# A change to a kernel

A Trainium2 kernel in Tile. Each change is traced through the code before it is run; then its result is given, and at the end why.

## The inputs

From the reference program:

~~~python
kernel_name = 'mk_flamingo_gated_d4_seqx_r4_4b5ea9'
~~~

The reference program's inputs, by name, type and shape:

~~~text
x: float32 [4, 512, 256]
ctx_1024: float32 [4, 64, 256]
mask_BxS_ff1: float32 [4, 512]
mask_BxS2_ik0: int32 [4, 64]
g_xattn: float32 [4]
g_ffn: float32 [4]
L0_xattn_Wf: float32 [256, 256]
L0_xattn_Wh: float32 [256, 256]
L0_xattn_b_att: float32 [256]
L0_xattn_v: float32 [256]
L0_xattn_W_ih0: float32 [1024, 512]
L0_xattn_W_hh0: float32 [1024, 256]
L0_xattn_b_ih0: float32 [1024]
L0_xattn_b_hh0: float32 [1024]
L0_xattn_W_ih1: float32 [1024, 256]
L0_xattn_W_hh1: float32 [1024, 256]
L0_xattn_b_ih1: float32 [1024]
L0_xattn_b_hh1: float32 [1024]
L0_ffn_w1: float32 [8, 256, 1024]
L0_ffn_b1: float32 [8, 1024]
L0_ffn_w2: float32 [8, 1024, 256]
L0_ffn_b2: float32 [8, 256]
L0_ffn_wr: float32 [256, 8]
L0_ffn_br: float32 [8]
L1_xattn_Wq_c: float32 [256, 256]
L1_xattn_bq_c: float32 [256]
L1_xattn_Wk_s: float32 [256, 256]
L1_xattn_bk_s: float32 [256]
L1_xattn_Wv_s: float32 [256, 256]
L1_xattn_bv_s: float32 [256]
L1_xattn_Wq_s: float32 [256, 256]
L1_xattn_bq_s: float32 [256]
L1_xattn_Wk_c: float32 [256, 256]
L1_xattn_bk_c: float32 [256]
L1_xattn_Wv_c: float32 [256, 256]
L1_xattn_bv_c: float32 [256]
L1_xattn_Wg: float32 [256, 512]
L1_xattn_bg: float32 [256]
L1_ffn_router_w: float32 [256, 8]
L1_ffn_w1: float32 [8, 256, 512]
L1_ffn_w3: float32 [8, 256, 512]
L1_ffn_w2: float32 [8, 512, 256]
L2_xattn_Ws: float32 [256, 256]
L2_xattn_W: float32 [256, 256]
L2_xattn_w: float32 [256, 1]
L2_xattn_b: float32 [1, 256]
L2_xattn_Wcw: float32 [1, 256]
L2_xattn_bcw: float32 [1]
L2_xattn_Wcb: float32 [1, 256]
L2_xattn_bcb: float32 [1]
L2_ffn_Wr: float32 [256, 8]
L2_ffn_br: float32 [8]
L2_ffn_W1: float32 [8, 256, 1024]
L2_ffn_b1: float32 [8, 1024]
L2_ffn_W2: float32 [8, 1024, 256]
L2_ffn_b2: float32 [8, 256]
L3_xattn_Wq: float32 [1024, 256]
L3_xattn_Wk: float32 [1024, 256]
L3_xattn_Wv: float32 [1024, 256]
L3_xattn_Wo: float32 [256, 1024]
L3_xattn_bo: float32 [256]
L3_ffn_rhs: float32 [256, 256]
~~~

## The kernel

This version passes the check below. Parts that the changes do not touch are left out, as marked.

~~~python
from collections import deque
from contextlib import ExitStack
import numpy as np
import concourse.bass as bass
import concourse.tile as tile
from concourse import bass_isa, mybir
from concourse._compat import with_exitstack
from concourse.bass import ds, ts
from concourse.masks import make_identity
FP = mybir.dt.float32
BF = mybir.dt.bfloat16
I32 = mybir.dt.int32
# ... lines 13 to 16 left out
P = 128
NB, S, D = 4, 512, 256
SC = 64
NT = NB * S
NJ = NT // P
TPB = S // P
NBLK = S // P
KD = D // P
NE = 8
# ... lines 26 to 28 left out
class Net:
    def __init__(self, ctx, tc, a):
        self.tc, self.nc, self.a = tc, tc.nc, a
        nc = self.nc
        keep = ctx.enter_context(tc.tile_pool(name="keep", bufs=1))
        self.keep = keep
        self.xtok = keep.tile([P, NJ, D], FP, name="xtok")
        xv = a["x"].rearrange("(j p) d -> p j d", p=P)
        for b in range(NB):
            nc.sync.dma_start(self.xtok[:, ts(b, TPB), :], xv[:, ts(b, TPB), :])
        self.ident = keep.tile([P, P], FP, name="ident")
        make_identity(nc, self.ident)
        self.eps = keep.tile([P, 1], FP, name="eps")
        nc.vector.memset(self.eps, 1e-5)
        graw = keep.tile([P, 2, 4], FP, name="graw")
        nc.sync.dma_start(graw[:, 0, :], a["g_xattn"].partition_broadcast(P))
        nc.sync.dma_start(graw[:, 1, :], a["g_ffn"].partition_broadcast(P))
        self.gate = keep.tile([P, 2, 4], FP, name="gate")
        nc.scalar.activation(self.gate, graw, AF.Tanh)
        self.before = keep.tile([P, NE, NE], FP, name="before")
        nc.gpsimd.memset(self.before, 1.0)
        nc.gpsimd.affine_select(
            out=self.before, in_=self.before, compare_op=ALU.is_gt, fill=0.0, base=0,
            pattern=[[1, NE], [-1, NE]], channel_multiplier=0,
        )
        self.weights = ctx.enter_context(tc.tile_pool(name="weights", bufs=2))
        self.ready = {part: deque() for part in ("up", "down")}
        order = [
            (layer, e) for layer in range(3) for _ in range(NBLK if layer == 0 else NB)
            for e in range(NE)
        ]
        self.coming = {part: deque(order) for part in ("up", "down")}
    def context(self):
        nc = self.nc
        self.ctxT = self.keep.tile([P, KD, NB * SC], FP, name="ctxT")
        with self.tc.tile_pool(name="ctxp", bufs=1) as pool, self.tc.tile_pool(
            name="ctxps", bufs=2, space=PSUM
# ... lines 66 to 73 left out
    def fetch(self, part=None):
        nc, a = self.nc, self.a
        for part in (part,) if part else ("up", "down"):
# ... lines 77 to 80 left out
                w = self.weights.tile([P, F_MOE[layer] // P, D], FP, name=f"down_{layer}_{e}", tag="down")
                nc.sync.dma_start(w, a[f"L{layer}_w2"][e])
            else:
                w = self.weights.tile([P, 2048], FP, name=f"up_{layer}_{e}", tag="up")
# ... lines 85 to 91 left out
            self.ready[part].append((layer, e, w))
    def take(self, part, layer, e):
        got = self.ready[part].popleft()
        assert got[:2] == (layer, e)
        return got[2]
# ... lines 97 to 105 left out
class Later:
    ENGINES = ("PE", "ACT", "DVE", "POOL", "SP")
    LAG = {"PE": 0, "ACT": 1, "DVE": 1, "POOL": 2, "SP": 4}
    def __init__(self, net):
        self.net = net
        self.queue = {e: deque() for e in self.ENGINES}
        self.soon = {e: deque() for e in self.ENGINES}
        self.step = self.place = 0
        self.lag = True
        self.taken = {}
        self.table = None
    def add(self, engine, fn, after=(), cost=1.0, soon=False, takes=None, frees=None):
        task = {
            "fn": fn, "after": [t for t in after if t], "cost": cost, "at": None, "on": engine,
# ... lines 120 to 123 left out
        (self.soon if soon else self.queue)[engine].append(task)
        return task
    def ready(self, task):
        taken = self.taken.get(task["takes"], ())
        for t in (*task["after"], *(taken[0]["end"] for _ in taken[1:2])):
            if t["at"] is None:
# ... lines 130 to 136 left out
    def fill(self, engine, budget):
        self.place += 1
        done = 0
        while True:
            q = next((q for q in (self.soon[engine], self.queue[engine]) if q and self.ready(q[0])), None)
            if q is None or (q[0]["cost"] > budget + 1e-6):
                return done
            task = q.popleft()
            for ins in task["fn"]() or ():
                if ins is not None:
                    self.net.tc.keep_in_program_order(ins)
# ... lines 148 to 158 left out
def lstm(net):
    tc, nc, a = net.tc, net.nc, net.a
    with ExitStack() as st:
        big = st.enter_context(tc.tile_pool(name="l_big", bufs=1))
# ... lines 163 to 177 left out
        with tc.tile_pool(name="l_set", bufs=1) as pool, tc.tile_pool(
            name="l_setps", bufs=2, space=PSUM
        ) as psp:
# ... lines 181 to 249 left out
            nc.scalar.activation(rstd, mv[:, :, 1], AF.Sqrt, bias=net.eps)
            nc.vector.reciprocal(rstd, rstd)
        ctx = dict(
            one=st.enter_context(tc.tile_pool(name="l_one", bufs=1)),
            two=st.enter_context(tc.tile_pool(name="l_two", bufs=2)),
            step=st.enter_context(tc.tile_pool(name="l_step", bufs=2)),
            ps=st.enter_context(tc.tile_pool(name="l_ps", bufs=1, space=PSUM)),
            up=st.enter_context(tc.tile_pool(name="l_up", bufs=2, space=PSUM)),
            down=st.enter_context(tc.tile_pool(name="l_down", bufs=2, space=PSUM)),
        )
        recurrence(net, w, ctx)
def recurrence(net, w, pools):
# ... lines 262 to 265 left out
    ps = {
        "a": psp.tile([P, 64], FP, name="psa"),
        "f": psp.tile([P, 256], FP, name="psf"),
        "r": [psp.tile([P, SC], FP, name=f"psr{p}") for p in range(2)],
# ... lines 270 to 282 left out
    for t in range(S):
# ... lines 284 to 346 left out
def gates_of_x(net, out, ge, t):
    sel = net.ident.rearrange("p (b t) -> p b t", b=NB)[:, :, t % 32]
    for q in range(4):
        net.tc.keep_in_program_order(net.nc.tensor.matmul(
# ... lines 351 to 365 left out
def block_tasks(net, later, w, m, pools, i, hb, cb):
    nc = net.nc
    one, two, up, down = pools["one"], pools["two"], pools["up"], pools["down"]
# ... lines 369 to 371 left out
    for gc in range(8):
# ... lines 373 to 385 left out
        def act(gc=gc, cell=cell):
            if gc == 0:
                box["g"] = two.tile([P, 8, 512], FP, name="g2", tag="h")
            yield nc.scalar.activation(
                box["g"][:, gc, :], cell["ps"], AF.Tanh, bias=w["b1"][:, gc : gc + 1],
                scale=0.5 if gc // 2 == 2 else 0.25,
            )
        acts.append(add("ACT", act, [last, w.get("_last6")], frees=head))
# ... lines 394 to 401 left out
    def act(c):
        g = box["g"]
        yield nc.scalar.activation(g[:, 4 + c], g[:, c], AF.Tanh, scale=0.25)
# ... lines 405 to 407 left out
    hs = [add("POOL", lambda c=c: cell_state(c), acts) for c in range(2)]
    hs = [add("ACT", lambda c=c: act(c), [hs[c]]) for c in range(2)]
    hs = [add("POOL", lambda c=c: hid(c), [hs[c]]) for c in range(2)]
    sums = []
    for b in range(NB):
# ... lines 413 to 432 left out
        t = add("PE", turn, hs, takes="up")
        add("DVE", lambda put=put: put(0), [t], 0.7)
        p1 = add("DVE", lambda put=put: put(1), [t], 0.7, frees=t)
        sums.append(add("DVE", total, [p1]))
    def root():
        box["rs"] = two.tile([P, NB], FP, name="rs")
        later.table = "sqrt"
        yield nc.scalar.activation(box["rs"], box["mv"][:, :, 1], AF.Sqrt, bias=net.eps)
# ... lines 441 to 443 left out
    for b in range(NB):
# ... lines 445 to 461 left out
        outs.append(add("ACT", out, [t], frees=t))
# ... lines 463 to 471 left out
    def tile(name, *shape):
        box[name] = two.tile([P, *shape], FP, name=f"r_{name}")
        return box[name]
    v, N4 = nc.vector, (NB, NE)
    steps = [
# ... lines 477 to 481 left out
        lambda: v.tensor_tensor(tile("same", *N4, NE), bc(box["e"], 2, NE), bc(box["e"], 3, NE), ALU.is_equal),
        lambda: v.tensor_mul(box["same"], box["same"], bc(net.before, 1, NB)),
# ... lines 484 to 489 left out
        lambda: v.tensor_mul(tile("comb", *N4), box["two"], bc(box["den"], 2, NE)),
        lambda: v.tensor_scalar_mul(box["comb"], box["comb"], net.gate[:, 1, 0:1]),
# ... lines 492 to 506 left out
    comb = last
# ... lines 508 to 521 left out
    def first(e, ex):
        gs = []
        for f in range(8):
# ... lines 525 to 534 left out
            def act(f=f, cell=cell):
# ... lines 536 to 538 left out
                yield nc.scalar.activation(
                    ex["h"][:, f, :], cell["ps"], AF.Gelu, bias=m["b1"][:, e, f : f + 1]
                )
            gs.append(([lambda h=h, k=k, part=part: part(h, k) for h in range(2) for k in range(KD)], act))
        return gs
    def second(e, ex):
        gs = []
        for b in range(NB):
            cell = {}
            def part(f, b=b, cell=cell):
                if "down" not in ex:
                    ex["down"] = net.take("down", 0, e)
                if not cell:
                    cell["ps"] = down.tile([P, D], FP, name="ps_down", tag="down")
                yield nc.tensor.matmul(
                    cell["ps"], lhsT=ex["h"][:, f, ts(b, P)], rhs=ex["down"][:, f, :],
                    start=f == 0, stop=f == 7,
                )
            def put(b=b, cell=cell):
                xj = net.xtok[:, b * TPB + i, :]
                yield nc.vector.scalar_tensor_tensor(
                    xj, cell["ps"], box["comb"][:, b, e : e + 1], xj, ALU.mult, ALU.add
                )
            gs.append(([lambda f=f, part=part: part(f) for f in range(8)], put))
        return gs
# ... lines 564 to 566 left out
    for ph in range(NE + 1):
        ups = first(ph, exs[ph]) if ph < NE else []
        dns = second(ph - 1, exs[ph - 1]) if ph else []
# ... lines 570 to 572 left out
        while todo_u or todo_d:
            for _ in range(2):
                if todo_u:
                    f, g = todo_u.pop(0)
                    first_one = f is g[0][0]
# ... lines 578 to 582 left out
                    if f is g[0][-1]:
# ... lines 584 to 587 left out
            for _ in range(2):
                if todo_d:
                    f, g = todo_d.pop(0)
                    first_one = f is g[0][0]
# ... lines 592 to 596 left out
                    if f is g[0][-1]:
# ... lines 598 to 607 left out
def lstm_step(net, sp, ps, w, later, ge, t, h, hnew, cnew, ga, ganext):
    nc = net.nc
    pin = net.tc.keep_in_program_order
# ... lines 611 to 630 left out
    pin(nc.scalar.activation(e[:, 0], e[:, 0], AF.Tanh))
    for c in range(2):
        pin(nc.scalar.activation(e[:, 1, c], e[:, 1, c], AF.Tanh))
# ... lines 634 to 647 left out
    for p in range(2):
        pin(nc.vector.tensor_reduce(stat[:, p, 0:1], ps["r"][p], AX.X, ALU.max, negate=True))
        pin(nc.scalar.activation(
            al[:, p], ps["r"][p], AF.Exp, bias=stat[:, p, 0:1], accum_out=stat[:, p, 1:2]
# ... lines 652 to 669 left out
    if t + 1 < S:
        gates_of_x(net, psf, ge, t + 1)
    pin(nc.scalar.activation(
        ga[:, 0:4].rearrange("p g c b -> p (g c) b"), gt[:, :, 0:NB], AF.Tanh, scale=0.5
    ))
    u = sp.tile([P, 2, 2, NB], FP, name="u")
    pin(nc.vector.scalar_tensor_tensor(
        u.rearrange("p g c b -> p g (c b)"), ga[:, 0:2].rearrange("p g c b -> p g (c b)"), 1.0,
        ga.rearrange("p (s x) c b -> p s x (c b)", x=2)[:, 1:3, 0], ALU.add, ALU.mult,
    ))
    pin(nc.vector.scalar_tensor_tensor(ganext[:, 4], u[:, 1], 0.5, u[:, 0], ALU.mult, ALU.add))
    tcn = sp.tile([P, 2, NB], FP, name="tcn")
    pin(nc.scalar.activation(tcn, ganext[:, 4], AF.Tanh, scale=0.5))
    if later.table:
        pin(nc.scalar.activation(w["spare"][0:1, 0:1], w["spare"][0:1, 1:2], AF.Exp))
        later.table = None
    pin(nc.vector.scalar_tensor_tensor(hnew, ga[:, 3], 1.0, tcn, ALU.add, ALU.mult))
    pin(nc.gpsimd.tensor_copy(cnew, ganext[:, 4]))
    later.fill("POOL", 1)
    later.fill("SP", 4)
def weave(main, side, ratio):
    due = 0.0
    for _ in main:
        due += ratio
        while due >= 1:
            due -= 1
            next(side, None)
    for _ in side:
        pass
def run(pieces):
    for _ in pieces:
        pass
# ... lines 702 to 711 stand in the diff
        self.down = ctx.enter_context(tc.tile_pool(name="t_down", bufs=2, space=PSUM))
        self.side = ctx.enter_context(tc.tile_pool(name="t_side", bufs=2, space=PSUM))
        self.acc = ctx.enter_context(tc.tile_pool(name="t_acc", bufs=1, space=PSUM))
    def ps(self, *shape):
# ... lines 716 to 722 stand in the diff
        nc.vector.bn_stats(stats[:, i, :], net.xtok[:, b * TPB + i, :])
        nc.vector.bn_aggr(mv[:, i, :], stats[:, i, :])
    rstd = pool.tile([P, TPB], FP, name="ln_rstd")
    nc.scalar.activation(rstd, mv[:, :, 1], AF.Sqrt, bias=net.eps)
    nc.vector.reciprocal(rstd, rstd)
    yield
    xn = out["xn"] = pool.tile([P, TPB, D], FP, name="xn")
    for i in range(TPB):
        nc.vector.tensor_scalar(
            xn[:, i, :], net.xtok[:, b * TPB + i, :], mv[:, i, 0:1], rstd[:, i : i + 1],
            ALU.subtract, ALU.mult,
        )
    yield
    if turned:
        xT = out["xT"] = pool.tile([P, KD, S], FP, name="xT", bufs=3)
        for k in range(KD):
            ps = t.ps(P, TPB, P)
            for i in range(TPB):
                nc.tensor.transpose(ps[:, i, :], xn[:, i, ts(k, P)], net.ident)
            src = ps.rearrange("p i t -> p (i t)")
            if k:
                nc.scalar.copy(xT[:, k, :], src)
            else:
                nc.vector.tensor_copy(xT[:, k, :], src)
            yield
def load_router(net, layer, pool):
    nc, a = net.nc, net.a
    m = {"wr": pool.tile([P, KD, NE], FP, name=f"wr{layer}")}
    nc.sync.dma_start(m["wr"], a[f"L{layer}_wr"])
    if layer == 2:
        for n, shape in (("br", [P, NE]), ("b1", [P, NE, F_MOE[2] // P]), ("b2", [NE, D])):
            m[n] = pool.tile(shape, FP, name=f"m2_{n}")
            src = a[f"L2_{n}"]
            nc.sync.dma_start(m[n], src.partition_broadcast(P) if n == "br" else src)
# ... lines 757 to 763 stand in the diff
    lg = pool.tile([P, TPB, NE], FP, name="lg")
    if layer == 1:
        nc.vector.tensor_copy(lg, ps)
    else:
        nc.vector.tensor_add(lg, ps, bc(m["br"], 1, TPB))
    yield
    mx = pool.tile([P, TPB], FP, name="mx")
    nc.vector.tensor_reduce(mx, lg, AX.X, ALU.max)
    pr = pool.tile([P, TPB, NE], FP, name="pr")
    nc.vector.tensor_sub(pr, lg, bc(mx, 2, NE))
    nc.scalar.activation(pr, pr, AF.Exp)
    yield
    den = pool.tile([P, TPB], FP, name="den")
    if layer == 2:
        nc.vector.tensor_reduce(den, pr, AX.X, ALU.add)
        nc.vector.reciprocal(den, den)
        nc.vector.tensor_mul(pr, pr, bc(den, 2, NE))
    key = lg if layer == 1 else pr
    over = pool.tile([P, TPB, NE, NE], FP, name="over")
    same = pool.tile([P, TPB, NE, NE], FP, name="same")
    nc.vector.tensor_tensor(over, bc(key, 2, NE), bc(key, 3, NE), ALU.is_gt)
    nc.vector.tensor_tensor(same, bc(key, 2, NE), bc(key, 3, NE), ALU.is_equal)
    nc.vector.tensor_mul(same, same, bc(net.before, 1, TPB))
    nc.vector.tensor_add(over, over, same)
    rank = pool.tile([P, TPB, NE], FP, name="rank")
    nc.vector.tensor_reduce(rank, over, AX.X, ALU.add)
    yield
    comb = out["comb"] = pool.tile([P, TPB, NE], FP, name="comb")
    if layer == 2:
        nc.vector.tensor_mul(over, over, bc(pr, 2, NE))
        nc.vector.tensor_reduce(comb, over, AX.X, ALU.add)
        nc.vector.tensor_add(comb, comb, pr)
        nc.vector.tensor_single_scalar(comb, comb, 0.8, ALU.is_lt)
        nc.vector.tensor_single_scalar(rank, rank, 0.5, ALU.is_lt)
        nc.vector.tensor_max(comb, comb, rank)
        nc.vector.tensor_mul(comb, comb, pr)
    else:
        two = pool.tile([P, TPB, NE], FP, name="two")
        nc.vector.scalar_tensor_tensor(two, rank, 1.5, pr, ALU.is_lt, ALU.mult)
        nc.vector.tensor_reduce(den, two, AX.X, ALU.add)
        nc.vector.reciprocal(den, den)
        nc.vector.tensor_mul(comb, two, bc(den, 2, NE))
    if layer == 1:
        nc.vector.tensor_scalar(comb, comb, net.gate[:, 1, 1:2], 0.5, ALU.mult, ALU.mult)
    else:
        nc.vector.tensor_scalar_mul(comb, comb, net.gate[:, 1, layer : layer + 1])
# ... lines 810 to 816 stand in the diff
        ps = t.ps(NE, TPB, P)
        for i in range(TPB):
            nc.tensor.transpose(ps[:, i, :], out["comb"][:, i, :], net.ident)
        combT = pool.tile([NE, S], FP, name="combT")
        nc.scalar.copy(combT, ps.rearrange("p i t -> p (i t)"))
        yield
        for h in range(2):
            ps = t.ps(P, 2, D)
            for i in range(2):
                mm(nc, ps[:, i, :], [(combT[:, ts(2 * h + i, P)], m["b2"])])
            xj = net.xtok[:, b * TPB + 2 * h : b * TPB + 2 * h + 2, :]
            nc.vector.tensor_add(xj, xj, ps)
# ... lines 829 to 835 stand in the diff
        up, down = net.take("up", layer, e), net.take("down", layer, e)
        h = t.moe_pool.tile([P, nfc, S], FP, name=f"h{layer}", tag="h")
        for f in range(nfc):
            ps = t.up.tile([P, S], FP, name="ps_up", tag="up")
            if layer == 1:
                mm(nc, ps, ((up[:, 0, k, ts(f, P)], xs[k]) for k in range(KD)))
                pu = t.up.tile([P, S], FP, name="ps_up3", tag="up")
                mm(nc, pu, ((up[:, 1, k, ts(f, P)], xs[k]) for k in range(KD)))
                nc.scalar.activation(h[:, f, :], ps, AF.Tanh, scale=0.5)
                nc.vector.scalar_tensor_tensor(h[:, f, :], h[:, f, :], 1.0, ps, ALU.add, ALU.mult)
                nc.vector.tensor_mul(h[:, f, :], h[:, f, :], pu)
            else:
                mm(nc, ps, ((up[:, k, ts(f, P)], xs[k]) for k in range(KD)))
                nc.scalar.activation(h[:, f, :], ps, AF.Relu, bias=m["b1"][:, e, f : f + 1])
            yield
        net.fetch("up")
        for i in range(TPB):
            j = b * TPB + i
            ps = t.down.tile([P, D], FP, name="ps_down", tag="down")
            mm(nc, ps, ((h[:, f, ts(i, P)], down[:, f, :]) for f in range(nfc)))
            nc.vector.scalar_tensor_tensor(
                net.xtok[:, j, :], ps, got["comb"][:, i, e : e + 1], net.xtok[:, j, :],
                ALU.mult, ALU.add,
            )
            yield
        net.fetch("down")
def load_l1(net, pool):
    nc, a = net.nc, net.a
    w = {}
    for n in ("wqc", "wks", "wvs", "wqs", "wkc", "wvc"):
        w[n] = pool.tile([P, KD, D], FP, name=f"l1_{n}")
        nc.sync.dma_start(w[n], a[f"L1_{n}"])
    w["wg"] = pool.tile([P, 2 * KD, D], FP, name="l1_wg")
    nc.sync.dma_start(w["wg"], a["L1_wg"])
    w["b"] = pool.tile([P, 7, 2], FP, name="l1_b")
    nc.sync.dma_start(w["b"], a["L1_b"])
    w["interp"] = pool.tile([SC, S], FP, name="l1_interp")
    nc.sync.dma_start(w["interp"], a["interp"])
    return w
# ... lines 875 to 881 stand in the diff
        w[f"{n}T"] = pool.tile([P, 2, NB * SC], FP, name=f"{n}T")
        for oc in range(2):
            ps = t.ps(P, NB * SC)
            mm(nc, ps, ((w[f"w{n}"][:, k, ts(oc, P)], net.ctxT[:, k, :]) for k in range(KD)))
            nc.vector.tensor_scalar_add(w[f"{n}T"][:, oc, :], ps, w["b"][:, BIAS[n], oc : oc + 1])
    w["vs"] = pool.tile([SC, NB, D], FP, name="vs")
    for b in range(NB):
        ps = t.ps(SC, D)
        mm(nc, ps, ((net.ctxT[:, k, ts(b, SC)], w["wvs"][:, k, :]) for k in range(KD)))
# ... lines 891 to 897 stand in the diff
    yield from norm(t, b, got)
    xs = [got["xT"][:, k, :] for k in range(KD)]
    qcT = pool.tile([P, 2, S], FP, name="qcT")
    kcT = pool.tile([P, 2, S], FP, name="kcT")
    for dst, n in ((qcT, "qc"), (kcT, "kc")):
        for oc in range(2):
            ps = t.ps(P, S)
            mm(nc, ps, ((w[f"w{n}"][:, k, ts(oc, P)], xs[k]) for k in range(KD)))
            nc.scalar.activation(dst[:, oc, :], ps, AF.Identity, bias=b_of(n, oc))
            yield
    vc = pool.tile([P, TPB, D], FP, name="vc")
    for h in range(2):
        ps = t.ps(P, 2, D)
        for i in range(2):
            mm(nc, ps[:, i, :], (
                (xs[k][:, ts(2 * h + i, P)], w["wvc"][:, k, :]) for k in range(KD)
            ))
        nc.vector.tensor_copy(vc[:, ts(h, 2), :], ps)
        yield
    ps = t.ps(P, TPB, SC)
    for i in range(TPB):
        mm(nc, ps[:, i, :], (
            (qcT[:, oc, ts(i, P)], w["ksT"][:, oc, ts(b, SC)]) for oc in range(2)
        ))
    m1 = pool.tile([P, TPB], FP, name="m1")
    nc.vector.tensor_reduce(m1, ps, AX.X, ALU.max)
    a1 = pool.tile([P, TPB, SC], FP, name="a1")
    nc.vector.tensor_sub(a1, ps, bc(m1, 2, SC))
    nc.scalar.activation(a1, a1, AF.Exp, scale=1.0 / 16)
    yield
    ps = t.ps(SC, S)
    mm(nc, ps, ((w["qsT"][:, oc, ts(b, SC)], kcT[:, oc, :]) for oc in range(2)))
    m2 = pool.tile([SC, 3], FP, name="m2")
    nc.vector.tensor_reduce(m2[:, 0:1], ps, AX.X, ALU.max)
    nc.vector.tensor_scalar_mul(m2[:, 0:1], m2[:, 0:1], -1.0 / 16)
    a2 = pool.tile([SC, S], FP, name="a2")
    nc.scalar.activation(a2, ps, AF.Exp, bias=m2[:, 0:1], scale=1.0 / 16, accum_out=m2[:, 1:2])
    yield
    nc.vector.tensor_reduce(m1, a1, AX.X, ALU.add)
    nc.vector.reciprocal(m1, m1)
    nc.vector.tensor_mul(a1, a1, bc(m1, 2, SC))
    nc.vector.reciprocal(m2[:, 2:3], m2[:, 1:2])
    nc.vector.tensor_scalar_mul(a2, a2, m2[:, 2:3])
# ... lines 941 to 944 left out
    a1T = pool.tile([SC, S], FP, name="a1T")
# ... lines 946 to 958 left out
    mix = pool.tile([P, 4, S], FP, name="mix")
    for oc in range(2):
        ps = t.ps(P, S)
        mm(nc, ps, [(w["vs"][:, b, ts(oc, P)], a1T)])
        nc.scalar.activation(mix[:, oc, :], ps, AF.Identity, bias=b_of("vs", oc))
        ps = t.ps(P, S)
# ... lines 965 to 967 left out
    out = pool.tile([P, 2, S], FP, name="out")
    for oc in range(2):
        ps = t.ps(P, S)
        mm(nc, ps, ((w["wg"][:, kk, ts(oc, P)], mix[:, kk, :]) for kk in range(4)))
        nc.scalar.activation(out[:, oc, :], ps, AF.Tanh, bias=w["hbg"][:, oc : oc + 1], scale=0.5)
# ... lines 973 to 977 left out
        )
        nc.vector.scalar_tensor_tensor(
            out[:, oc, :], out[:, oc, :], 0.5, mix[:, 2 + oc, :], ALU.mult, ALU.add
        )
        yield
    for h in range(2):
        ps = t.ps(P, 2, 2, P)
        for i in range(2):
            for oc in range(2):
                nc.tensor.transpose(ps[:, i, oc, :], out[:, oc, ts(2 * h + i, P)], net.ident)
        xj = net.xtok[:, b * TPB + 2 * h : b * TPB + 2 * h + 2, :].rearrange("p i d -> p (i d)")
        nc.vector.scalar_tensor_tensor(
            xj, ps.rearrange("p i o t -> p (i o t)"), net.gate[:, 0, 1:2], xj, ALU.mult, ALU.add
        )
        yield
def load_l2(net, pool):
    nc, a = net.nc, net.a
    w = {}
    for n in ("ws", "w"):
        w[n] = pool.tile([P, KD, D], FP, name=f"l2_{n}")
        nc.sync.dma_start(w[n], a[f"L2_{n}"])
    w["vec"] = pool.tile([P, 4, KD], FP, name="l2_vec")
    nc.sync.dma_start(w["vec"], a["L2_vec"])
    w["bc"] = pool.tile([P, 2], FP, name="l2_bc")
    nc.sync.dma_start(w["bc"][:, 0:1], a["L2_bcw"].partition_broadcast(P))
    nc.sync.dma_start(w["bc"][:, 1:2], a["L2_bcb"].partition_broadcast(P))
    w["mask"] = pool.tile([P, NB * SC], I32, name="l2_mask")
    nc.sync.dma_start(w["mask"], a["mask"].partition_broadcast(P))
# ... lines 1006 to 1012 stand in the diff
    w["txtT"] = pool.tile([P, KD, NB * SC], FP, name="txtT")
    for ec in range(KD):
        ps = t.ps(P, NB * SC)
        mm(nc, ps, ((w["ws"][:, k, ts(ec, P)], net.ctxT[:, k, :]) for k in range(KD)))
        nc.vector.tensor_scalar_add(w["txtT"][:, ec, :], ps, w["vec"][:, 1, ec : ec + 1])
        yield
    w["cw"] = pool.tile([P, 2, NB * SC], FP, name="cw")
    rep = pool.tile([P, 2, KD, P], FP, name="rep")
    for m in range(2):
        nc.vector.tensor_copy(rep[:, m], bc(w["vec"][:, 2 + m, :], 2, P))
        ps = t.ps(P, NB * SC)
        mm(nc, ps, ((rep[:, m, k, :], net.ctxT[:, k, :]) for k in range(KD)))
        nc.vector.tensor_copy(w["cw"][:, m, :], ps)
        yield
    w["off"] = pool.tile([P, NB, SC], FP, name="off")
    offv = w["off"].rearrange("p b s -> p (b s)")
    nc.vector.tensor_copy(offv, w["mask"])
    nc.vector.tensor_scalar(offv, offv, -1.0, 1.0, ALU.mult, ALU.add)
    nc.vector.tensor_scalar_mul(offv, offv, -1e30)
# ... lines 1032 to 1063 stand in the diff
    ps = t.ps(P, TPB, P)
    for i in range(TPB):
        nc.tensor.transpose(ps[:, i, :], rt[:, ts(i, P)], net.ident)
    rho = pool.tile([P, TPB, SC], FP, name="rho")
    for i in range(TPB):
        nc.vector.tensor_add(
            rho[:, i, :].rearrange("p (q i) -> p q i", q=4),
            ps[:, i, :].rearrange("p (q i) -> p q i", q=4)[:, :, 0:16],
            w["off"][:, b, :].rearrange("p (q i) -> p q i", q=4),
        )
    yield
    mx = pool.tile([P, TPB], FP, name="mx")
    nc.vector.tensor_reduce(mx, rho, AX.X, ALU.max)
    nc.vector.tensor_sub(rho, rho, bc(mx, 2, SC))
    nc.scalar.activation(rho, rho, AF.Exp)
    yield
    nc.vector.tensor_reduce(mx, rho, AX.X, ALU.add)
    nc.vector.reciprocal(mx, mx)
    wb = pool.tile([P, 2, TPB], FP, name="wb")
    prod = pool.tile([P, TPB, SC], FP, name="prod")
    for m in range(2):
        nc.vector.tensor_mul(prod, rho, bc(w["cw"][:, m, ts(b, SC)], 1, TPB))
        nc.vector.tensor_reduce(wb[:, m, :], prod, AX.X, ALU.add)
        nc.vector.tensor_mul(wb[:, m, :], wb[:, m, :], mx)
        nc.scalar.activation(wb[:, m, :], wb[:, m, :], AF.Tanh, bias=w["bc"][:, m : m + 1])
# ... lines 1089 to 1095 stand in the diff
            scale=wb[:, 0, i : i + 1],
        )
    yield
    xb = net.xtok[:, ts(b, TPB), :]
    for h in range(2):
        nc.vector.tensor_add(xb[:, ts(h, 2), :], xb[:, ts(h, 2), :], y[:, ts(h, 2), :])
    yield
NP = 8
def load_l3(net, pool):
    nc, a = net.nc, net.a
    w = {}
    w["wq"] = pool.tile([P, KD, 1024], FP, name="l3_wq")
    wkv = pool.tile([P, 2, KD, 1024], FP, name="l3_wkv", tag="atT")
    w["wk"], w["wv"] = wkv[:, 0], wkv[:, 1]
    for n in ("wk", "wv", "wq"):
        nc.sync.dma_start(w[n], a[f"L3_{n}"])
    w["wo"] = pool.tile([P, NP, D], FP, name="l3_wo")
    nc.sync.dma_start(w["wo"], a["L3_wo"])
    w["bo"] = pool.tile([1, D], FP, name="l3_bo")
    nc.sync.dma_start(w["bo"], a["L3_bo"])
    w["rhs"] = pool.tile([P, KD, D], FP, name="l3_rhs")
    nc.sync.dma_start(w["rhs"], a["L3_rhs"])
# ... lines 1118 to 1124 stand in the diff
    w["v"] = pool.tile([P, NB, NP, 64], FP, name="v")
    for pr in range(NP):
        ps = t.ps(P, NB * SC)
        mm(nc, ps, ((w["wk"][:, k, ts(pr, P)], net.ctxT[:, k, :]) for k in range(KD)))
        nc.vector.tensor_copy(w["kT"][:, pr, :], ps)
        yield
    for b in range(NB):
        ps = t.ps(P, 512)
        for par in range(2):
            mm(nc, ps[ts(par, 64), :], (
                (net.ctxT[:, k, ts(b, SC)], w["wv"][:, k, ts(par, 512)]) for k in range(KD)
            ))
        nc.scalar.copy(w["v"][:, b].rearrange("p n d -> p (n d)"), ps)
        yield
    w["identb"] = pool.tile([P, P], BF, name="identb")
    nc.vector.tensor_copy(w["identb"], net.ident)
    ab = pool.tile([P, KD, D], FP, name="ab")
    rsc = w["rsc"] = pool.tile([P, D], FP, name="rsc")
    for k in range(KD):
        nc.vector.scalar_tensor_tensor(
            ab[:, k, :], w["rhs"][:, k, :], -1.0, w["rhs"][:, k, :], ALU.mult, ALU.max
        )
    nc.vector.tensor_max(ab[:, 0, :], ab[:, 0, :], ab[:, 1, :])
    nc.gpsimd.partition_all_reduce(rsc, ab[:, 0, :], P, bass_isa.ReduceOp.max)
    yield
    nc.vector.tensor_scalar(rsc, rsc, 1e-12, 1.0 / 127.0, ALU.max, ALU.mult)
    rinv = pool.tile([P, D], FP, name="rinv")
    nc.vector.reciprocal(rinv, rsc)
    w["qr"] = pool.tile([P, KD, D], BF, name="qr")
    for k in range(KD):
        nc.vector.tensor_mul(ab[:, k, :], w["rhs"][:, k, :], rinv)
        nc.vector.tensor_scalar(ab[:, k, :], ab[:, k, :], ROUND, ROUND, ALU.add, ALU.subtract)
        nc.vector.tensor_scalar(w["qr"][:, k, :], ab[:, k, :], 127.0, -127.0, ALU.min, ALU.max)
# ... lines 1158 to 1164 stand in the diff
    for pr in range(NP):
        ps = t.ps(P, S)
        mm(nc, ps, ((w["wq"][:, k, ts(pr, P)], got["xT"][:, k, :]) for k in range(KD)))
        nc.scalar.copy(qT[:, pr, :], ps)
        yield
    atT = pool.tile([P, NP, S], FP, name="atT", tag="atT")
    for i in range(TPB):
        at = pool.tile([P, NP, 2, SC], FP, name="at", bufs=2)
        ev = at.rearrange("p n o s -> p o n s")
        m = pool.tile([P, 2, NP], FP, name="m", bufs=2)
        for par in range(2):
            ps = t.ps(P, NP, SC)
            r = ts(par, 64)
            for pr in range(NP):
                mm(nc, ps[:, pr, :], [(qT[r, pr, ts(i, P)], w["kT"][r, pr, ts(b, SC)])])
            nc.vector.tensor_reduce(m[:, par, :], ps, AX.X, ALU.max)
            nc.vector.tensor_sub(ev[:, par], ps, bc(m[:, par, :], 2, SC))
            yield
        nc.scalar.activation(at, at, AF.Exp, scale=0.125)
        sm = pool.tile([P, NP, 2], FP, name="sm", bufs=2)
        nc.vector.tensor_reduce(sm, at, AX.X, ALU.add)
        nc.vector.reciprocal(sm, sm)
        nc.vector.tensor_mul(at, at, bc(sm, 3, SC))
        yield
        for half in range(2):
            pt = t.ps(P, 4, P)
            for n in range(4):
                nc.tensor.transpose(
                    pt[:, n, :], at[:, half * 4 + n].rearrange("p o s -> p (o s)"), net.ident
                )
            nc.scalar.copy(atT[:, ts(half, 4), ts(i, P)], pt)
            yield
    oT = pool.tile([P, NP, S], FP, name="oT", tag="qo")
    for pr in range(NP):
        ps = t.ps(P, S)
        for par in range(2):
            r = ts(par, 64)
            mm(nc, ps[r, :], [(w["v"][r, b, pr, :], atT[r, pr, :])])
        if pr % 2:
            nc.scalar.copy(oT[:, pr, :], ps)
        else:
            nc.vector.tensor_copy(oT[:, pr, :], ps)
        yield
    for i in range(TPB):
        ps = t.ps(P, D)
        mm(nc, ps, [(oT[:, pr, ts(i, P)], w["wo"][:, pr, :]) for pr in range(NP)] + [
            (w["ones"], w["bo"])
        ])
        xj = net.xtok[:, b * TPB + i, :]
        nc.vector.scalar_tensor_tensor(xj, ps, net.gate[:, 0, 3:4], xj, ALU.mult, ALU.add)
# ... lines 1215 to 1221 stand in the diff
    lsc = pool.tile([P, TPB], FP, name="lsc")
    linv = pool.tile([P, TPB], FP, name="linv")
    nc.vector.tensor_reduce(lsc, xn, AX.X, ALU.max, apply_absolute_value=True)
    nc.vector.tensor_scalar(lsc, lsc, 1e-12, 1.0 / 127.0, ALU.max, ALU.mult)
    nc.vector.reciprocal(linv, lsc)
    yield
    ov = out.rearrange("(j p) d -> p j d", p=P)
    for i in range(TPB):
        j = b * TPB + i
        y = pool.tile([P, D], FP, name="yq", bufs=3)
        nc.vector.tensor_scalar(y, xn[:, i, :], linv[:, i : i + 1], ROUND, ALU.mult, ALU.add)
        nc.vector.tensor_scalar(y, y, ROUND, 127.0, ALU.subtract, ALU.min)
        ql = pool.tile([P, D], BF, name="ql", bufs=3)
        nc.vector.tensor_scalar_max(ql, y, -127.0)
        pt = t.side.tile([P, KD, P], BF, name="pt", tag="side")
        for k in range(KD):
            nc.tensor.transpose(pt[:, k, :], ql[:, ts(k, P)], w["identb"])
        qT = pool.tile([P, KD, P], BF, name="qqT", bufs=3)
        nc.scalar.copy(qT, pt)
        ps = t.ps(P, D)
        mm(nc, ps, ((qT[:, k, :], w["qr"][:, k, :]) for k in range(KD)))
        nc.vector.scalar_tensor_tensor(y, ps, lsc[:, i : i + 1], w["rsc"], ALU.mult, ALU.mult)
        nc.vector.scalar_tensor_tensor(
            y, y, net.gate[:, 1, 3:4], net.xtok[:, j, :], ALU.mult, ALU.add
        )
        nc.sync.dma_start(ov[:, j, :], y)
        yield
@with_exitstack
def gated_blocks_kernel(ctx: ExitStack, tc: tile.TileContext, a, out):
    net = Net(ctx, tc, a)
    net.context()
    lstm(net)
    t = Tail(net, ctx)
    mp = ctx.enter_context(tc.tile_pool(name="routers", bufs=1))
    got = [{} for _ in range(NB)]
    got2 = [{} for _ in range(NB)]
    with tc.tile_pool(name="attn2", bufs=1) as p2:
        with tc.tile_pool(name="attn1", bufs=1) as p1:
            w1 = load_l1(net, p1)
            m1, m2 = load_router(net, 1, mp), load_router(net, 2, mp)
            w2 = load_l2(net, p2)
            context_l1(t, w1, p1)
            def layer1(b):
                return chain(both_ways(t, w1, p1, b), ready_moe(t, 1, m1, b, got[b]))
# ... lines 1266 to 1276 stand in the diff
        return chain(heads(t, w3, p3, b), quantised(t, w3, p3, b, out))
    weave(moe(t, 2, m2, 1, got2[1]), chain(context_l3(t, w3, p3), layer3(0)), 0.75)
    weave(moe(t, 2, m2, 2, got2[2]), layer3(1), 0.6)
    weave(moe(t, 2, m2, 3, got2[3]), layer3(2), 0.6)
    run(layer3(3))
def _rows(m):
    m = np.asarray(m)
    k, n = m.shape[-2:]
    m = m.reshape(*m.shape[:-2], k // P, P, n)
    return np.ascontiguousarray(np.swapaxes(m, -3, -2))
def _col(v):
    return np.ascontiguousarray(np.asarray(v).reshape(2, P).T)
def _unit(v):
    v = np.asarray(v).reshape(-1, 4, 2, 32)
    return np.ascontiguousarray(v.transpose(1, 3, 0, 2).reshape(P, -1))
def _interpolation():
    pos = (np.arange(S, dtype=np.float32) + np.float32(0.5)) * np.float32(SC / S) - np.float32(0.5)
    pos = np.clip(pos, 0.0, SC - 1).astype(np.float32)
    lo = np.floor(pos).astype(np.int32)
    hi = np.minimum(lo + 1, SC - 1)
    w = pos - lo.astype(np.float32)
    m = np.zeros((SC, S), np.float32)
    np.add.at(m, (lo, np.arange(S)), np.float32(1) - w)
    np.add.at(m, (hi, np.arange(S)), w)
    return m
def _layout(i):
    i = {k: np.asarray(v) for k, v in i.items()}
    a = {
        "x": i["x"].reshape(NT, D),
        "ctx": i["ctx_1024"].reshape(NB * SC, D),
        "mask": i["mask_BxS2_ik0"].reshape(NB * SC),
        "g_xattn": i["g_xattn"],
        "g_ffn": i["g_ffn"],
        "interp": _interpolation(),
    }
# ... lines 1312 to 1327 left out
    for layer, (w1, b1, w2, b2, wr, br) in {
        0: ("w1", "b1", "w2", "b2", "wr", "br"),
        2: ("W1", "b1", "W2", "b2", "Wr", "br"),
    }.items():
        n = f"L{layer}_ffn_"
        a[f"L{layer}_w1"], a[f"L{layer}_w2"] = _rows(i[n + w1]), _rows(i[n + w2])
# ... lines 1334 to 1336 left out
    for n in ("w1", "w3", "w2"):
# ... lines 1338 to 1354 left out
def kernel(**inputs):
# ... lines 1356 to 1369 left out
    return r.results[0]["out_0_dram"].reshape(NB, S, D)
~~~

## The check

Each version is built for the chip and then run in the instruction-level simulator with its race detector on. The run must end, and the outputs must be finite and agree with the reference within bounds. A version can fail by a data race, a semaphore race, a deadlock, NaN or inf, wrong values, a read of memory that it has not written, or a refusal by the build. The simulator fills memory that was never written with NaN and refuses most reads of bytes that still belong to an earlier tile. Tile gives a tile its slot at its first write; tiles of one tag take their slots in the order in which the code first writes them, while other ready work may be reordered; a deadlock over slots is found when the kernel is built.

## Change 1, to the kernel above

~~~diff
--- before.py
+++ after.py
@@ -702,10 +702,21 @@
 def chain(*gens):
     for g in gens:
         yield from g
+class InOrder:
+    def __init__(self, tc, engine):
+        self.tc, self.engine = tc, engine
+    def __getattr__(self, name):
+        fn = getattr(self.engine, name)
+        return lambda *a, **k: self.tc.keep_in_program_order(fn(*a, **k))
+class Ordered:
+    def __init__(self, tc):
+        self.nc, self.tensor = tc.nc, InOrder(tc, tc.nc.tensor)
+    def __getattr__(self, name):
+        return getattr(self.nc, name)
 class Tail:
     def __init__(self, net, ctx):
         tc = net.tc
-        self.net = net
+        self.net, self.nc = net, Ordered(tc)
         self.norm_pool = ctx.enter_context(tc.tile_pool(name="t_norm", bufs=2))
         self.moe_pool = ctx.enter_context(tc.tile_pool(name="t_moe", bufs=2))
         self.up = ctx.enter_context(tc.tile_pool(name="t_up", bufs=3, space=PSUM))
@@ -716,7 +727,7 @@
         return self.side.tile(list(shape), FP, name="ps_side", tag="side")
 def norm(t, b, out, turned=True):
     net, pool = t.net, t.norm_pool
-    nc = net.nc
+    nc = t.nc
     stats = pool.tile([P, TPB, 6], FP, name="ln_stats")
     mv = pool.tile([P, TPB, 2], FP, name="ln_mv")
     for i in range(TPB):
@@ -757,7 +768,7 @@
     return m
 def route(t, layer, m, xT, out):
     net, pool = t.net, t.moe_pool
-    nc = net.nc
+    nc = t.nc
     ps = t.ps(P, TPB, NE)
     for i in range(TPB):
         mm(nc, ps[:, i, :], ((xT[:, k, ts(i, P)], m["wr"][:, k, :]) for k in range(KD)))
@@ -810,7 +821,7 @@
     yield
 def ready_moe(t, layer, m, b, out):
     net, pool = t.net, t.moe_pool
-    nc = net.nc
+    nc = t.nc
     yield from norm(t, b, out)
     yield from route(t, layer, m, out["xT"], out)
     if layer == 2:
@@ -829,7 +840,7 @@
             yield
 def moe(t, layer, m, b, got):
     net = t.net
-    nc = net.nc
+    nc = t.nc
     nfc = F_MOE[layer] // P
     xs = [got["xT"][:, k, :] for k in range(KD)]
     for e in range(NE):
@@ -875,7 +886,7 @@
 BIAS = {n: i for i, n in enumerate(("qc", "ks", "vs", "qs", "kc", "vc", "g"))}
 def context_l1(t, w, pool):
     net = t.net
-    nc = net.nc
+    nc = t.nc
     w["hbg"] = pool.tile([P, 2], FP, name="hbg")
     nc.vector.tensor_scalar_mul(w["hbg"], w["b"][:, 6, :], 0.5)
     for n in ("ks", "qs"):
@@ -891,7 +902,7 @@
         nc.vector.tensor_copy(w["vs"][:, b, :], ps)
 def both_ways(t, w, pool, b):
     net = t.net
-    nc = net.nc
+    nc = t.nc
     def b_of(n, oc):
         return w["b"][:, BIAS[n], oc : oc + 1]
     got = {}
@@ -1006,7 +1017,7 @@
     return w
 def context_l2(t, w, pool):
     net = t.net
-    nc = net.nc
+    nc = t.nc
     w["wslide"] = pool.tile([P, KD, 63], FP, name="wslide")
     nc.vector.memset(w["wslide"], 0.0)
     nc.vector.tensor_copy(w["wslide"][:, :, 31], w["vec"][:, 0, :])
@@ -1032,32 +1043,38 @@
     yield
 def additive(t, w, pool, b):
     net = t.net
-    nc = net.nc
+    nc = t.nc
     got = {}
     yield from norm(t, b, got)
-    featT = pool.tile([P, KD, S], FP, name="featT")
+    featT = pool.tile([P, KD, S], FP, name="featT", tag="fy")
     for ec in range(KD):
         ps = t.ps(P, S)
         mm(nc, ps, ((w["w"][:, k, ts(ec, P)], got["xT"][:, k, :]) for k in range(KD)))
         nc.vector.tensor_copy(featT[:, ec, :], ps)
         yield
     psr = t.acc.tile([P, S], FP, name="psr", tag="psr")
-    for i in range(16):
-        for ec in range(KD):
-            hs = []
-            for q in range(4):
-                col = b * SC + 16 * q + i
-                h = pool.tile([P, S], FP, name="h", bufs=6)
-                nc.scalar.activation(
-                    h, featT[:, ec, :], AF.Tanh, bias=w["txtT"][:, ec, col : col + 1]
-                )
-                hs.append(h)
+    groups = [(i, ec) for i in range(16) for ec in range(KD)]
+    before = None
+    for i, ec in [*groups, (None, None)]:
+        hs = []
+        for q in range(4) if i is not None else ():
+            col = b * SC + 16 * q + i
+            h = pool.tile([P, S], FP, name="h", bufs=8)
+            nc.scalar.activation(
+                h, featT[:, ec, :], AF.Tanh, bias=w["txtT"][:, ec, col : col + 1]
+            )
+            hs.append(h)
+            if q == 1:
+                yield
+        if before:
+            j, fc, old = before
             for q in range(4):
                 nc.tensor.matmul(
-                    psr[ts(q, 32), :], lhsT=w["wslide"][:, ec, 31 - i : 63 - i], rhs=hs[q],
-                    start=i == 0 and ec == 0, stop=i == 15 and ec == KD - 1,
+                    psr[ts(q, 32), :], lhsT=w["wslide"][:, fc, 31 - j : 63 - j], rhs=old[q],
+                    start=j == 0 and fc == 0, stop=j == 15 and fc == KD - 1,
                 )
-            yield
+        before = (i, ec, hs)
+        yield
     rt = pool.tile([P, S], FP, name="rt")
     nc.vector.tensor_copy(rt, psr)
     yield
@@ -1089,7 +1106,7 @@
     wbv = wb.rearrange("p m j -> p (m j)")
     nc.vector.tensor_scalar_mul(wbv, wbv, net.gate[:, 0, 2:3])
     yield
-    y = pool.tile([P, TPB, D], FP, name="y")
+    y = pool.tile([P, TPB, D], FP, name="y", tag="fy")
     for i in range(TPB):
         nc.scalar.activation(
             y[:, i, :], got["xn"][:, i, :], AF.Identity, bias=wb[:, 1, i : i + 1],
@@ -1118,7 +1135,7 @@
     return w
 def context_l3(t, w, pool):
     net = t.net
-    nc = net.nc
+    nc = t.nc
     w["ones"] = pool.tile([1, P], FP, name="ones")
     nc.vector.memset(w["ones"], 1.0)
     w["kT"] = pool.tile([P, NP, NB * SC], FP, name="kT")
@@ -1158,7 +1175,7 @@
     yield
 def heads(t, w, pool, b):
     net = t.net
-    nc = net.nc
+    nc = t.nc
     got = {}
     yield from norm(t, b, got)
     qT = pool.tile([P, NP, S], FP, name="qT", tag="qo")
@@ -1215,7 +1232,7 @@
         yield
 def quantised(t, w, pool, b, out):
     net = t.net
-    nc = net.nc
+    nc = t.nc
     got = {}
     yield from norm(t, b, got, turned=False)
     xn = got["xn"]
@@ -1266,11 +1283,11 @@
             def layer2(b):
                 return chain(additive(t, w2, p2, b), ready_moe(t, 2, m2, b, got2[b]))
             run(layer1(0))
-            weave(moe(t, 1, m1, 0, got[0]), chain(layer1(1), context_l2(t, w2, p2)), 0.7)
-            weave(moe(t, 1, m1, 1, got[1]), chain(layer1(2), layer2(0)), 1.5)
-            weave(moe(t, 1, m1, 2, got[2]), chain(layer1(3), layer2(1)), 1.5)
-        weave(moe(t, 1, m1, 3, got[3]), layer2(2), 0.95)
-        weave(moe(t, 2, m2, 0, got2[0]), layer2(3), 0.65)
+            weave(moe(t, 1, m1, 0, got[0]), chain(layer1(1), context_l2(t, w2, p2)), 0.75)
+            weave(moe(t, 1, m1, 1, got[1]), chain(layer1(2), layer2(0)), 2.1)
+            weave(moe(t, 1, m1, 2, got[2]), chain(layer1(3), layer2(1)), 2.1)
+        weave(moe(t, 1, m1, 3, got[3]), layer2(2), 1.6)
+        weave(moe(t, 2, m2, 0, got2[0]), layer2(3), 1.1)
     p3 = ctx.enter_context(tc.tile_pool(name="attn3", bufs=1))
     w3 = load_l3(net, p3)
     def layer3(b):
~~~

### Trace

1. The diff, hunk by hunk.
- `InOrder` and `Ordered`: every `nc.tensor` call through `t.nc` goes through `keep_in_program_order`. Other engines pass through `__getattr__` unchanged.
- `Tail.nc`: new field. `norm`, `route`, `ready_moe`, `moe`, `context_l1`, `both_ways`, `context_l2`, `context_l3`, `heads` and `quantised` now use it.
- `additive`: uses `t.nc`; `featT` and `y` share tag `fy`; `h` goes from 6 to 8 buffers; `psr` matmuls run one group late; extra yields.
- Weave ratios: 0.7 to 0.75, 1.5 to 2.1 (twice), 0.95 to 1.6, 0.65 to 1.1.

2. Wrapper legality. `nc.tensor.transpose(...)` becomes a lambda that calls the real method and hands its instruction to `keep_in_program_order`, as `gates_of_x` does. `nc.vector`, `nc.scalar`, `nc.gpsimd` and `nc.sync` resolve on the real `nc`. The body of `mm` is left out; it receives `nc`, so its matmuls go by the wrapper's `tensor`. This closes as a build question, but it fixes the PE order of the whole tail to the order of tracing.

3. The delayed `psr` group. `groups` has 32 entries plus `(None, None)`.
- Trip 0 (0,0): four `h` written, `before` is None, no matmul.
- Trip 1 (0,1): four more `h`, then matmuls for j=0, fc=0 with start true, into quadrants 0, 32, 64, 96.
- Trip 16 (8,0): writes its `h`, then matmuls (7,1), columns 24:56 of `wslide`, neither start nor stop.
- Trip 32 (None, None): `range(4)` is replaced by `()`, matmuls (15,1), columns 16:48, stop true.
All 32 groups reach `psr` once before `rt` is copied. The Trainium skill's PSUM page gives the zero region as bank times written quadrants, so the four starts clear only their own quadrants. Correct.

4. Are eight `h` enough? At trip n, four of n-1 and four of n are live. Trip n+1's first `h` needs trip n-1's, whose matmul was traced in trip n. No wait points forward. Closed.

5. Tag `fy`, bufs=1. `featT` is 2*512*4 = 4096 B and `y` is 4*256*4 = 4096 B. `featT`'s last read is the tanh of (15,1); `y` is written after that, and its readers, the `xb` adds, precede the next `featT`. Space: h adds 2*2048 = 4096 B, sharing frees 4096 B, net zero. Closed.

6. With PE now fixed, does any slot wait point at a PE instruction traced later? Take `xT`: `pool.tile([P, KD, S], FP, name="xT", bufs=3)` in `t_norm`, kept across weaves by `out["xT"]`, because `moe` reads `got["xT"]` in `xs`.
- After weave 2 (`moe(1,1)` beside `layer1(2)`, `layer2(0)`): the tiles for `got[2]` and `got2[0]` are live. `got2[0]` is read only by `moe(t, 2, m2, 0, ...)`, in weave 5.
- Weave 3 (`moe(1,2)` beside `layer1(3)`, `layer2(1)`): `both_ways(3)` takes the third slot and frees it; `ready_moe` for `got[3]` takes that slot. Live: got[2], got2[0], got[3], which is all three.
- `additive` of `layer2(1)` then calls `norm` and needs a fourth `xT`. The only slot that can come free is got[2]'s, released by the last `up` matmul of expert 7 in `moe(1,2)`.

7. Where is that request in trace order? The `up` tile is 2048 elements and layer 1 indexes it as [2, KD, F], so F is at most 512. With nfc = 4 the moe has 8*(4+4) = 64 yields. The side runs 2.1 items per yield. `norm` has 4 yields and `both_ways` roughly twenty in all, some of them in omitted lines; `ready_moe` has about nine. The `additive` norm therefore starts near side item 30 to 35, about main yield 16, with experts 2 to 7 still to trace. Even a count off by a factor of two leaves it before expert 7.

8. Follow the wait. `additive` traces `mm(nc, ps, ((w["w"][:, k, ...], got["xT"][:, k, :]) ...)`, a PE read of the new `xT`. That `xT` cannot be first written until expert 7's `up` matmuls, `xs[k]` from got[2], have run. Those matmuls are later on PE and, since `moe` also has `nc = t.nc`, pinned behind the `additive` matmul. The cycle is: `additive` matmul, its `xT` copy, the got[2] slot, expert 7 matmul, `additive` matmul.

9. Did this wait exist before? Yes, but as a mere delay: PE instructions of the tail were unpinned, so ready `moe` matmuls (own pools `t_up`, `t_down`) could be scheduled ahead of the waiting `additive` ones. The pin removes that freedom. The tag's slot order does not help, since no assignment gives a fourth live tile a place among three.

10. A check that it does not hinge on weave 3's yield count. In weave 4, `moe(1,3)` reads got[3] while got2[0] and got2[1] also wait for later moes, again three live. `layer2(2)` starts with `additive`'s `norm` at once: at ratio 1.6, four norm yields pass after about three main yields, and its `featT` matmuls precede nearly all of `moe(1,3)`. The same cycle closes there.

11. `comb` is a second instance. It lives in `t_moe` with bufs=2; got[1], got[2] and got2[0] overlap in weave 2. `ready_moe` for layer 2 has a pinned `nc.tensor.transpose(ps[:, i, :], out["comb"][:, i, :], ...)`. Whether it falls before the end of `moe(1,1)` depends on omitted yields, so it stays only possible in weave 2.

12. Races or wrong values elsewhere: data flow is unchanged outside `additive`, which steps 3 to 5 close. What decides is the slot cycle, independent of timing and met while the kernel is scheduled. The forecast is a deadlock reported by the build, from `xT` with three slots and PE held in program order.

Verdict before the run: it deadlocks (chance of passing: 12 in 100).

### Result

The version deadlocked.

~~~text
DeadlockException: Deadlock detected!
Tile up_1_1_46082 (needed by I-46083, InstDMACopy from kernel.py::87) is waiting for a slot of tag 'up' of pool 'weights' (bufs=2); all of that tag's slots are held by up_1_0_45933, up_1_7_45767.
Tile down_1_1_46109 (needed by I-46110, InstDMACopy from kernel.py::82) is waiting for a slot of tag 'down' of pool 'weights' (bufs=2); all of that tag's slots are held by down_1_0_46028, down_1_7_45842.
Tile comb_46019 (needed by I-46021, InstTensorReduce from kernel.py::805) is waiting for a slot of tag 'comb' (without tag= or offset=, a tile's tag is its name) of pool 't_moe' (bufs=2); all of that tag's slots are held by comb_44617, comb_45162.
If the tiles on a line above must be live at the same time, raise bufs= for their tag or give some of them another tag.
  line 1384, in kernel: with _tile.TileContext(nc) as tc:
~~~

## Trying a fix

Step 11 found it: `comb_46019`, written by layer 2's reduce (line 805), waits while `comb_44617` and `comb_45162`, likely got[1]'s and got[2]'s, fill `bufs=2`; `up` and `down` stall behind. Later weaves hold four; steps 6 to 10 show four `xT` for three slots. Both need four.

~~~diff
--- before.py
+++ after.py
@@ -746,5 +746,5 @@
     yield
     if turned:
-        xT = out["xT"] = pool.tile([P, KD, S], FP, name="xT", bufs=3)
+        xT = out["xT"] = pool.tile([P, KD, S], FP, name="xT", bufs=4)
         for k in range(KD):
             ps = t.ps(P, TPB, P)
@@ -800,5 +800,5 @@
     nc.vector.tensor_reduce(rank, over, AX.X, ALU.add)
     yield
-    comb = out["comb"] = pool.tile([P, TPB, NE], FP, name="comb")
+    comb = out["comb"] = pool.tile([P, TPB, NE], FP, name="comb", bufs=4)
     if layer == 2:
         nc.vector.tensor_mul(over, over, bc(pr, 2, NE))
@@ -829,5 +829,5 @@
         for i in range(TPB):
             nc.tensor.transpose(ps[:, i, :], out["comb"][:, i, :], net.ident)
-        combT = pool.tile([NE, S], FP, name="combT")
+        combT = pool.tile([NE, S], FP, name="combT", bufs=1)
         nc.scalar.copy(combT, ps.rearrange("p i t -> p (i t)"))
         yield
@@ -909,5 +909,5 @@
     yield from norm(t, b, got)
     xs = [got["xT"][:, k, :] for k in range(KD)]
-    qcT = pool.tile([P, 2, S], FP, name="qcT")
+    qcT = pool.tile([P, 2, S], FP, name="qcT", tag="qcout")
     kcT = pool.tile([P, 2, S], FP, name="kcT")
     for dst, n in ((qcT, "qc"), (kcT, "kc")):
@@ -977,5 +977,5 @@
         nc.vector.tensor_scalar_add(mix[:, 2 + oc, :], ps, b_of("vc", oc))
         yield
-    out = pool.tile([P, 2, S], FP, name="out")
+    out = pool.tile([P, 2, S], FP, name="out", tag="qcout")
     for oc in range(2):
         ps = t.ps(P, S)
~~~

Counted in trace order, no weave holds more than four `comb` or four `xT`, including `heads` in the sixth, so every slot wait points backwards. The additions cost 4096 + 256 B per partition; `qcT` and `out` sharing one slot returns 4096 B and a single `combT` 2048 B. Both pairs are used one after the other in the printed lines. The risks are an omitted late reader of `qcT` and another slot wait not yet shown. Chance of passing: 85 in 100.

The patched version passed the check.

The pass confirms that the slots suffice and the tiles fit; it was run only in the simulator, not on a chip. It cures the deadlock and keeps the change's order and ratios. It gives up `combT`'s second slot and lets `out` wait for `qcT`. No run tested the `xT` hunk or the sharing alone.

## Why change 1 failed

The rule that decides: a slot comes free only when the tile's readers have finished, and in a fixed PE order no matmul may depend on a slot whose release needs a later matmul. It comes from the code and the build's message.

The overlap of results also stands in the earlier passing kernel. There the tail's calls were not pinned through `InOrder`, so expert 7's matmuls could go ahead.

On a chip. The build stops while the instructions are being ordered, so no program exists and nothing reaches a chip.

The trace in hindsight. The forecast was right, but its leading cause was not the one reported. Steps 6 to 8 supply the pinning mechanism and apply it to `xT` in the third weave; the build names `comb`, likely in the second.

Step 11 named the right tile but "stays only possible". With about 30 side items for `layer1(2)`, some unseen, about 77 for `additive` and 7 up to `comb`, 114 / 2.1 is about main yield 54 of 64, inside expert 6, which fits the ids. The pinned transpose of this `comb` comes one side item later, so before expert 7's `down` matmuls. It waits for the `comb`, whose slot is freed only by expert 7's last read of `got["comb"]`, and that read needs `down` matmuls pinned behind the transpose.

Step 12 is false as to what the build reports: "from `xT` with three slots"; the message names `comb` with two.

Step 7 rests on left-out yields; the printed lines give layer 1's `ready_moe` 8, not "about nine". The `xT` cycle was never run by itself: the patched version gives `xT` a fourth slot together with `comb`'s, so its pass does not show whether three would have failed.

To carry over. When a change pins one engine to program order across interleaved generators, count for every tag the results held for later stages against `bufs`. Start with the earliest weave and the smallest `bufs`, and check whether the releasing matmuls are traced after the waiting ones.
